# A change to a kernel

A Trainium2 kernel in Tile for eight cores. Each change is traced through the code before it is run; then its result is given, and at the end why.

## The reference

~~~python
import numpy as np
import jax
import jax.numpy as jnp
def _softmax(x, axis=-1):
    return jax.nn.softmax(x, axis=axis)
def _gelu(x):
    return jax.nn.gelu(x, approximate=True)
def _silu(x):
    return jax.nn.silu(x)
def _sigmoid(x):
    return jax.nn.sigmoid(x)
def _layernorm(x, axis=-1, eps=1e-05):
    m = jnp.mean(x, axis=axis, keepdims=True)
    v = jnp.var(x, axis=axis, keepdims=True)
    return (x - m) / jnp.sqrt(v + eps)
def _scatter_add(tgt, idx, src, axis=0):
    return tgt.at[idx].add(src)
def _segment_sum(src, seg, n):
    return jax.ops.segment_sum(src, seg, n)
kernel_name = 'mk_flamingo_gated_d1_seqx_r4_2f8323'
def setup_float32(seed: int=0):
    np.random.seed(seed)
    _w = jnp.asarray
    def _rec_inputs():
        import jax
        import jax.numpy as jnp
        _rk = jax.random.key(0)
        x = -7.109e-05 + 0.9999 * jax.random.normal(jax.random.fold_in(_rk, 1), (16, 128, 1024), jnp.float32)
        _lenS = 128 - jax.random.randint(jax.random.fold_in(_rk, 7), (16,), 0, max(1, 128 // 4) + 1, jnp.int32)
        _lenS2 = 128 - jax.random.randint(jax.random.fold_in(_rk, 8), (16,), 0, max(1, 128 // 4) + 1, jnp.int32)
        _ctx_4096P = jax.random.normal(jax.random.fold_in(_rk, 11), (16, 16, 1024), jnp.float32)
        _ctx_4096c = jax.random.dirichlet(jax.random.fold_in(_rk, 511), 0.3 * jnp.ones((16,), jnp.float32), (16, 128))
        _ctx_4096t = jnp.einsum('bsk,bkd->bsd', _ctx_4096c, _ctx_4096P)
        _ctx_4096t = _ctx_4096t * jax.lax.rsqrt(jnp.mean(jnp.square(_ctx_4096t)) + 1e-12) * 0.953939
        ctx_4096 = -2.6191e-05 + 0.999952 * (_ctx_4096t + 0.3 * jax.random.normal(jax.random.fold_in(_rk, 611), (16, 128, 1024), jnp.float32))
        _g = jax.random.normal(jax.random.fold_in(_rk, 9001), (2, 1), jnp.float32)
        _g = jnp.sign(_g) * jnp.maximum(jnp.abs(_g), 1.0) + (_g == 0) * 1.0
        g_xattn = _g[0]
        g_ffn = _g[1]
        return (x, ctx_4096, g_xattn, g_ffn)
    x, ctx_4096, g_xattn, g_ffn = _rec_inputs()
    def _L0_xattn_setup():
        import jax, jax.numpy as jnp
        import numpy as np
        TEXT_DIM = 1024
        FEATURE_DIM = 1024
        def _xavier_uniform(key, shape):
            fan_in, fan_out = (shape[1], shape[0])
            limit = float(np.sqrt(6.0 / (fan_in + fan_out)))
            return jax.random.uniform(key, shape, jnp.float32, -limit, limit)
        key = jax.random.key(0)
        k1, k2, k3, k4 = jax.random.split(key, 4)
        text = jax.random.normal(k1, (8, 512, TEXT_DIM), jnp.float32)
        features = jax.random.normal(k2, (8, 144, FEATURE_DIM), jnp.float32)
        Wq = _xavier_uniform(k3, (FEATURE_DIM, TEXT_DIM))
        bq = jnp.zeros((FEATURE_DIM,), jnp.float32)
        Wk = _xavier_uniform(k4, (FEATURE_DIM, FEATURE_DIM))
        bk = jnp.zeros((FEATURE_DIM,), jnp.float32)
        return {'text': text, 'features': features, 'Wq': Wq, 'bq': bq, 'Wk': Wk, 'bk': bk}
    _L0_xattn_all = _L0_xattn_setup()
    _L0_xattn_in = {k: v for k, v in _L0_xattn_all.items() if k in ('Wq', 'bq', 'Wk', 'bk')}
    del _L0_xattn_all
    def _L0_ffn_setup():
        import jax, jax.numpy as jnp
        import numpy as np
        IN_F = 1024
        OUT_F = 1024
        RANK = 8
        NUM_EXPERTS = 64
        TOP_K = 16
        ROUTER_DIM = 16
        ALPHA = 32
        SCALING = ALPHA / TOP_K
        BOTTLENECK = NUM_EXPERTS * RANK
        key = jax.random.key(0)
        ks = jax.random.split(key, 5)
        x = jax.random.normal(ks[0], (4, 1024, IN_F), dtype=jnp.float32)
        bound_a = float(np.sqrt(6.0 / IN_F))
        A_w = jax.random.uniform(ks[1], (BOTTLENECK, IN_F), jnp.float32, -bound_a, bound_a)
        B_w = jax.random.normal(ks[2], (OUT_F, BOTTLENECK), dtype=jnp.float32) * 0.02
        Wq_w = jax.random.normal(ks[3], (ROUTER_DIM, IN_F), dtype=jnp.float32) * 0.02
        keys = jax.random.normal(ks[4], (NUM_EXPERTS, ROUTER_DIM), dtype=jnp.float32) * 0.01
        return {'x': x, 'A_w': A_w, 'B_w': B_w, 'Wq_w': Wq_w, 'keys': keys}
    _L0_ffn_all = _L0_ffn_setup()
    _L0_ffn_in = {k: v for k, v in _L0_ffn_all.items() if k in ('A_w', 'B_w', 'Wq_w', 'keys')}
    del _L0_ffn_all
    return {'x': x, 'ctx_4096': ctx_4096, 'g_xattn': g_xattn, 'g_ffn': g_ffn, 'L0_xattn_Wq': _L0_xattn_in['Wq'], 'L0_xattn_bq': _L0_xattn_in['bq'], 'L0_xattn_Wk': _L0_xattn_in['Wk'], 'L0_xattn_bk': _L0_xattn_in['bk'], 'L0_ffn_A_w': _L0_ffn_in['A_w'], 'L0_ffn_B_w': _L0_ffn_in['B_w'], 'L0_ffn_Wq_w': _L0_ffn_in['Wq_w'], 'L0_ffn_keys': _L0_ffn_in['keys']}
def reference_float32(x, ctx_4096, g_xattn, g_ffn, L0_xattn_Wq, L0_xattn_bq, L0_xattn_Wk, L0_xattn_bk, L0_ffn_A_w, L0_ffn_B_w, L0_ffn_Wq_w, L0_ffn_keys):
    import jax
    import jax.numpy as jnp
    def _L0_xattn_ref(text, features, Wq, bq, Wk, bk):
        import jax, jax.numpy as jnp
        import numpy as np
        TEXT_DIM = 1024
        FEATURE_DIM = 1024
        def _xavier_uniform(key, shape):
            fan_in, fan_out = (shape[1], shape[0])
            limit = float(np.sqrt(6.0 / (fan_in + fan_out)))
            return jax.random.uniform(key, shape, jnp.float32, -limit, limit)
        Q = jnp.einsum('btx,dx->btd', text, Wq) + bq
        K = jnp.einsum('bpx,dx->bpd', features, Wk) + bk
        scale = 1.0 / jnp.sqrt(jnp.asarray(K.shape[-1], K.dtype))
        scores = jnp.einsum('btd,bpd->btp', Q, K) * scale
        attn = jax.nn.softmax(scores, axis=-1)
        attended = jnp.einsum('btp,bpd->btd', attn, features)
        return attended
    def _L0_ffn_ref(x, A_w, B_w, Wq_w, keys):
        import jax, jax.numpy as jnp
        import numpy as np
        IN_F = 1024
        OUT_F = 1024
        RANK = 8
        NUM_EXPERTS = 64
        TOP_K = 16
        ROUTER_DIM = 16
        ALPHA = 32
        SCALING = ALPHA / TOP_K
        BOTTLENECK = NUM_EXPERTS * RANK
        q = jnp.einsum('bsd,rd->bsr', x, Wq_w)
        scores = jnp.einsum('bsr,er->bse', q, keys)
        top_vals, top_idx = jax.lax.top_k(scores, TOP_K)
        top_w = jax.nn.softmax(top_vals, axis=-1)
        gate = jnp.sum(jax.nn.one_hot(top_idx, NUM_EXPERTS, dtype=top_w.dtype) * top_w[..., None], axis=-2)
        z = jnp.einsum('bsd,nd->bsn', x, A_w)
        z = z.reshape(*z.shape[:-1], NUM_EXPERTS, RANK)
        z_gated = (z * gate[..., None]).reshape(*z.shape[:-2], BOTTLENECK)
        out = jnp.einsum('bsn,on->bso', z_gated, B_w) * SCALING
        return out
    x = x + jnp.tanh(g_xattn[0]) * _L0_xattn_ref(_layernorm(x, axis=-1), ctx_4096, L0_xattn_Wq, L0_xattn_bq, L0_xattn_Wk, L0_xattn_bk)
    x = x + jnp.tanh(g_ffn[0]) * _L0_ffn_ref(_layernorm(x, axis=-1), L0_ffn_A_w, L0_ffn_B_w, L0_ffn_Wq_w, L0_ffn_keys)
    return x
_drawn_inputs = setup_float32
def setup_float32(seed=0):
    import zlib
    import numpy as np
    out = dict(_drawn_inputs(seed))
    spreads = {'L0_xattn_bq': (0.0, 0.52), 'L0_xattn_bk': (0.0, 0.8)}
    factors = {}
    for name, (base, spread) in spreads.items():
        noise = np.random.default_rng([zlib.crc32(name.encode()), seed]).standard_normal(out[name].shape)
        drawn = base * np.exp(spread * noise) if base else spread * noise
        out[name] = jnp.asarray(drawn.astype(out[name].dtype))
    for name, factor in factors.items():
        out[name] = (out[name] * factor).astype(out[name].dtype)
    return out
def setup_inputs():
    return {k: jnp.asarray(v).astype(jnp.bfloat16) for k, v in setup_float32(0).items()}
def reference(**inputs):
    out = reference_float32(**{k: v.astype(jnp.float32) for k, v in inputs.items()})
    return jax.tree.map(lambda v: v.astype(jnp.bfloat16), out)
~~~

## The kernel

This version passes the check below.

~~~python
import concourse.bass as bass
from concourse import mybir
from concourse.libnrt import (
    PhysicalAddress,
    get_dma_mask_from_physical,
    logical_to_physical_core_id,
)
from concourse.masks import make_identity
BF = mybir.dt.bfloat16
F32 = mybir.dt.float32
AF = mybir.ActivationFunctionType
OP = mybir.AluOpType
AX = mybir.AxisListType
EPS = 1e-5
NEG = -3.0e38
ALL8 = ("core_a", "core_b", "hbm")
def input_shard_spec():
    return {
        "x": (ALL8, None, None),
        "ctx_4096": (ALL8, None, None),
        "L0_xattn_Wq": (None, ("core_a", "core_b")),
        "L0_xattn_Wk": (None, "hbm"),
        "L0_ffn_A_w": (ALL8, None),
        "L0_ffn_B_w": (ALL8, None),
    }
def _to_rank0(arm):
    rank = arm.logical % 8
    me = int(arm) % 128
    dst = logical_to_physical_core_id(arm.logical - rank, arm.node_id_4, trn_type="TRN2")
    pa = PhysicalAddress.from_phys(dst)
    return rank, pa, get_dma_mask_from_physical(me, dst)
def kernel(tc, ins, outs):
    nc = tc.nc
    x, ctx = ins["x"], ins["ctx_4096"]
    Wq, Wk = ins["L0_xattn_Wq"], ins["L0_xattn_Wk"]
    bq = ins["L0_xattn_bq"]
    A, B = ins["L0_ffn_A_w"], ins["L0_ffn_B_w"]
    Wr, keys = ins["L0_ffn_Wq_w"], ins["L0_ffn_keys"]
    gx, gf = ins["g_xattn"], ins["g_ffn"]
    out = outs[0]
    GROUPS = [list(range(8))]
    PIECES = ((0, 0, 512), (0, 512, 512), (1, 0, 256), (1, 512, 512), (1, 256, 256))
    HEAD = ((1, 2, 1), (2, 5, 2), (5, 7, 1), (3, 4, 1), (7, 8, 1))
    PART = ((1, 3, 1), (4, 7, 1), (3, 8, 4))
    TAIL = ((1, 2, 1), (2, 5, 2), (5, 7, 1), (3, 8, 4))
    RUNS = [[range(*g) for g in gs] for gs in (HEAD, HEAD, PART, TAIL, PART)]
    with (
        tc.sbuf_pool(name="main", bufs=1) as sb,
        tc.sbuf_pool(name="work", bufs=2) as wk,
        tc.psum_pool(name="ps", bufs=4) as ps,
        tc.psum_pool(name="acc", bufs=1) as pacc,
    ):
        m_cols = (128, 128, 256)
        mall = [sb.tile([128, 8, 2 * n + n // 128], BF, name=f"mall{j}") for j, n in enumerate(m_cols)]
        wall_a = sb.tile([128, 8, 512], BF, name="wall_a")
        wall_b = sb.tile([128, 8, 512], BF, name="wall_b")
        gat = [
            [sb.tile([128, len(g), PIECES[p][2]], BF, name=f"gat{p}_{g[0]}") for g in RUNS[p]] for p in range(5)
        ]
        wq_sb = sb.tile([128, 8, 256], BF, name="wq_sb")
        wk_sb = [sb.tile([128, 8, 256], BF, name=f"wk_sb{c}") for c in range(2)]
        bq_sb = sb.tile([128, 8], BF, name="bq_sb")
        xs = [sb.tile([128, 1024], BF, name=f"xs{b}") for b in range(2)]
        cs = [sb.tile([128, 1024], BF, name=f"cs{b}") for b in range(2)]
        a_sb = sb.tile([64, 1024], BF, name="a_sb")
        b_sb = sb.tile([128, 512], BF, name="b_sb")
        wr_sb = sb.tile([16, 1024], BF, name="wr_sb")
        key_sb = sb.tile([64, 16], BF, name="key_sb")
        g_sb = sb.tile([128, 2], BF, name="g_sb")
        wq_v = Wq.rearrange("(p k) c -> p k c", k=8)
        wk_v = Wk.rearrange("(p k) c -> p k c", k=8)
        k_lo, k_hi = slice(0, 4), slice(4, 8)
        nc.sync.dma_start(wk_sb[0][:, k_lo, :], wk_v[:, k_lo, 0:256])
        nc.scalar.dma_start(wq_sb[:, k_lo, :], wq_v[:, k_lo, :])
        nc.sync.dma_start(wk_sb[0][:, k_hi, :], wk_v[:, k_hi, 0:256])
        nc.scalar.dma_start(wq_sb[:, k_hi, :], wq_v[:, k_hi, :])
        nc.scalar.dma_start(bq_sb[:], bq.rearrange("(p k) -> p k", k=8))
        nc.sync.dma_start(xs[0][:], x[0])
        nc.sync.dma_start(wk_sb[1][:, k_lo, :], wk_v[:, k_lo, 256:512])
        nc.sync.dma_start(wk_sb[1][:, k_hi, :], wk_v[:, k_hi, 256:512])
        nc.sync.dma_start(xs[1][:], x[1])
        nc.scalar.preload_act_table_set("natural_log_exp_and_others")
        nc.sync.dma_start(wr_sb[:], Wr[:, :])
        nc.sync.dma_start(key_sb[:], keys[:, :])
        nc.sync.dma_start(g_sb[:, 0:1], gx[:].partition_broadcast(128))
        nc.sync.dma_start(g_sb[:, 1:2], gf[:].partition_broadcast(128))
        warm = sb.tile([128, 512], BF, name="warm")
        nc.vector.memset(warm[:], 0.0)
        eps_t = sb.tile([128, 1], F32, name="eps_t")
        nc.vector.memset(eps_t[:], EPS)
        ident = sb.tile([128, 128], BF, name="ident")
        make_identity(nc, ident[:])
        x2p = [[pacc.tile([128, 512], F32, name=f"x2_{b}{h}") for h in range(2)] for b in range(2)]
        with tc.collective(
            replica_groups=GROUPS,
            shared_outs=[t[:] for t in (*mall, wall_a, wall_b, *(t for g in gat for t in g))],
            sems=25,
        ) as cc:
            s_m, s_wa, s_wb = cc.sems[0:3], cc.sems[3], cc.sems[4]
            s_g = [cc.sems[5:10], cc.sems[10:15], cc.sems[15:18], cc.sems[18:22], cc.sems[22:25]]
            def clear_banks():
                for i in range(7):
                    b, h = divmod(i % 4, 2)
                    nc.tensor.matmul(x2p[b][h][:], warm[:, 0:128], warm[:], start=True, stop=True)
            def keep_warm(n):
                pw = ps.tile([128, 512], F32, name="pw", tag="ps")
                for _ in range(n):
                    nc.tensor.matmul(pw[:], warm[:, 0:128], warm[:], start=True, stop=True)
            def m_acc(c, i):
                return x2p[0][0][:, i * 256 : (i + 1) * 256] if c == 0 else x2p[1][i][:, 0:256]
            def m_mm(c, k0, k1):
                for k in range(k0, k1):
                    for i in range(2):
                        nc.tensor.matmul(
                            m_acc(c, i), wq_sb[:, k, i * 128 : (i + 1) * 128], wk_sb[c][:, k, :],
                            start=False, stop=(k == 7), skip_group_check=True,
                        )
            def m_send(j, between=()):
                c, n = (0, 128) if j < 2 else (1, 256)
                c0 = 128 * j if j < 2 else 0
                mine = sb.tile([128, 2 * n + n // 128], BF, name=f"mine{j}")
                if c == 0:
                    nc.scalar.copy(
                        mine[:, 0:256].rearrange("p (i n) -> p i n", i=2),
                        x2p[0][0][:].rearrange("p (i n) -> p i n", i=2)[:, :, c0 : c0 + 128],
                    )
                else:
                    for i in range(2):
                        nc.scalar.copy(mine[:, i * 256 : (i + 1) * 256], m_acc(c, i))
                for f in between:
                    f()
                pu = ps.tile([128, 2], F32, name=f"pu{j}", tag="ps")
                for y in range(n // 128):
                    for k in range(8):
                        nc.tensor.matmul(
                            pu[:, y : y + 1], wk_sb[c][:, k, c0 + y * 128 : c0 + (y + 1) * 128], bq_sb[:, k : k + 1],
                            start=(k == 0), stop=(k == 7),
                        )
                nc.scalar.mul(mine[:, 2 * n : 2 * n + n // 128], pu[:, 0 : n // 128], 1.0 / 32)
                inc = cc.remote_dma_broadcast_einops(mall[j][:], mine[:], remote_sem=s_m[j], repeat="R p f -> S p R f")
                cc.wait_inc(s_m[j], inc, acquire=[mall[j][:]])
            xnT = sb.tile([128, 8, 2, 128], BF, name="xnT")
            rstd1 = [sb.tile([128, 1], F32, name=f"rstd1_{b}") for b in range(2)]
            h1 = [sb.tile([128, 1], F32, name=f"hl_{b}") for b in range(2)]
            st1 = [sb.tile([128, 2, 6], F32, name=f"st{b}") for b in range(2)]
            mv1 = [sb.tile([128, 2], F32, name=f"mv{b}") for b in range(2)]
            xn = [sb.tile([128, 1024], BF, name=f"xn{b}") for b in range(2)]
            def ln1_stats(b, h):
                nc.vector.bn_stats(st1[b][:, h, :], xs[b][:, h * 512 : (h + 1) * 512])
            def ln1_rstd(b):
                nc.vector.bn_aggr(mv1[b][:], st1[b][:].rearrange("p a b -> p (a b)"))
                ln = wk.tile([128, 1], F32, name="ln")
                nc.scalar.activation(ln[:], mv1[b][:, 1:2], AF.Ln, bias=eps_t[:])
                nc.scalar.activation(rstd1[b][:], ln[:], AF.Exp, scale=-0.5)
                nc.scalar.mul(h1[b][:], ln[:], 0.5)
            def ln1_xn(b):
                nc.vector.tensor_scalar(xn[b][:], xs[b][:], mv1[b][:, 0:1], rstd1[b][:], OP.subtract, OP.mult)
            def xn_trans(b):
                px = [ps.tile([128, 4, 128], BF, name=f"px{j}", tag="ps") for j in range(2)]
                for k in range(8):
                    nc.tensor.transpose(px[k // 4][:, k % 4, :], xn[b][:, k * 128 : (k + 1) * 128], ident[:])
                nc.vector.tensor_copy(xnT[:, 0:4, b, :], px[0][:])
                (nc.vector.tensor_copy if b else nc.scalar.copy)(xnT[:, 4:8, b, :], px[1][:])
            wm_a = sb.tile([128, 512], BF, name="wm_a")
            wm_b = sb.tile([128, 512], BF, name="wm_b")
            asum = sb.tile([64, 1], F32, name="asum")
            ac = sb.tile([64, 1024], BF, name="ac")
            def a_sum():
                nc.scalar.activation(ac[:], a_sb[:], AF.Identity, accum_out=asum[:])
            def a_center():
                nc.vector.tensor_scalar(asum[:], asum[:], 1.0 / 1024, None, OP.mult)
                nc.vector.tensor_scalar(ac[:], a_sb[:], asum[:], None, OP.subtract)
            def a_share():
                pa = ps.tile([128, 8, 64], BF, name="pa", tag="ps")
                for k in range(8):
                    nc.tensor.transpose(pa[:, k, :], ac[:, k * 128 : (k + 1) * 128], ident[:64, :64])
                nc.vector.tensor_copy(wm_a[:], pa[:].rearrange("p k n -> p (k n)"))
                inc = cc.remote_dma_broadcast_einops(wall_a[:], wm_a[:], remote_sem=s_wa, repeat="R p f -> S p R f")
                cc.wait_inc(s_wa, inc, acquire=[wall_a[:]])
            def b_share():
                pb = ps.tile([128, 4, 128], BF, name="pb", tag="ps")
                for k in range(4):
                    nc.tensor.transpose(pb[:, k, :], b_sb[:, k * 128 : (k + 1) * 128], ident[:])
                nc.scalar.mul(wm_b[:], pb[:].rearrange("p k n -> p (k n)"), tg[:, 1:2])
            def b_send():
                inc = cc.remote_dma_broadcast_einops(wall_b[:], wm_b[:], remote_sem=s_wb, repeat="R p f -> S p R f")
                cc.wait_inc(s_wb, inc, acquire=[wall_b[:]])
            gT = sb.tile([128, 8, 256], BF, name="gT")
            uf = [sb.tile([128, 2, n // 128], F32, name=f"uf{j}") for j, n in enumerate(m_cols)]
            flip = [0]
            T = [dict(), dict()]
            def g_tile(h, yy, b, act=None, bank=None, k0=0, k1=8):
                j, y2 = (yy, 0) if yy < 2 else (2, yy - 2)
                fresh = bank is not None
                if fresh:
                    c0 = 256 + h * 128
                    pg = x2p[1][bank][:, c0 : c0 + 128]
                elif k0:
                    pg = T[b]["pg", h, yy]
                else:
                    pg = ps.tile([128, 128], F32, name="pg", tag="ps")[:]
                T[b]["pg", h, yy] = pg
                for k in range(k0, k1):
                    ab, i = divmod(k, 2)
                    c0 = i * m_cols[j] + y2 * 128
                    nc.tensor.matmul(
                        pg, mall[j][:, ab * 2 + h, c0 : c0 + 128], xnT[:, k, b, :],
                        start=(k == 0 and not fresh), stop=(k == 7), skip_group_check=fresh,
                    )
                if k1 < 8:
                    return
                dst = gT[:, h * 4 + yy, b * 128 : (b + 1) * 128]
                flip[0] ^= 1
                if act is not None:
                    flip[0] = act
                if flip[0]:
                    nc.scalar.activation(dst, pg, AF.Identity, bias=uf[j][:, h, y2 : y2 + 1], scale=1.0 / 32)
                else:
                    nc.vector.tensor_scalar(dst, pg, 1.0 / 32, uf[j][:, h, y2 : y2 + 1], OP.mult, OP.add)
            cT = sb.tile([128, 8, 2, 128], BF, name="cT")
            def c_trans(b, j):
                pc = ps.tile([128, 4, 128], BF, name=f"pc{j}", tag="ps")
                for k in range(4):
                    c0 = (4 * j + k) * 128
                    nc.tensor.transpose(pc[:, k, :], cs[b][:, c0 : c0 + 128], ident[:])
                T[b]["pc"] = pc
                if not (b and j):
                    c_evac(b, j)
            def c_evac(b, j):
                (nc.scalar.copy if j else nc.vector.tensor_copy)(cT[:, 4 * j : 4 * j + 4, b, :], T[b]["pc"][:])
            tg = sb.tile([128, 2], F32, name="tg")
            tgr = [sb.tile([128, 1], F32, name=f"tgr{b}") for b in range(2)]
            def gates():
                neg1 = sb.tile([128, 2], F32, name="neg1")
                nc.gpsimd.memset(neg1[:], -1.0)
                nc.gpsimd.tensor_scalar(tg[:], g_sb[:], 40.0, None, OP.min)
                nc.scalar.activation(tg[:], tg[:], AF.Exp, scale=2.0)
                nc.gpsimd.tensor_scalar(tg[:], tg[:], 1.0, None, OP.add)
                nc.gpsimd.tensor_tensor(tg[:], tg[:], neg1[:], OP.pow)
                nc.gpsimd.tensor_scalar(tg[:], tg[:], -2.0, 1.0, OP.mult, OP.add)
                for b in range(2):
                    nc.gpsimd.tensor_scalar(tgr[b][:], tg[:, 0:1], rstd1[b][:], None, OP.mult)
                nc.gpsimd.tensor_scalar(tg[:, 1:2], tg[:, 1:2], 2.0, None, OP.mult)
            rsum = sb.tile([16, 1], F32, name="rsum")
            wrc = sb.tile([16, 1024], BF, name="wrc")
            keyT = sb.tile([16, 64], BF, name="keyT")
            wrT = sb.tile([128, 8, 64], BF, name="wrT")
            def router_sum():
                nc.scalar.activation(wrc[:], wr_sb[:], AF.Identity, accum_out=rsum[:])
            def router_weights():
                nc.gpsimd.tensor_scalar(rsum[:], rsum[:], 1.0 / 1024, None, OP.mult)
                nc.gpsimd.tensor_scalar(wrc[:], wr_sb[:], rsum[:], None, OP.subtract)
            def router_keys_mm():
                T[0]["pk"] = pk = ps.tile([16, 64], BF, name="pk", tag="ps")
                nc.tensor.transpose(pk[:], key_sb[:], ident[:64, :64])
            def router_keys():
                nc.vector.tensor_copy(keyT[:], T[0]["pk"][:])
            def router_weights_mm():
                pr = ps.tile([128, 8, 64], F32, name="pr", tag="ps")
                for k in range(8):
                    nc.tensor.matmul(pr[:, k, :], wrc[:, k * 128 : (k + 1) * 128], keyT[:], start=True, stop=True)
                nc.scalar.copy(wrT[:], pr[:])
            def scores(b):
                d = T[b]
                d["pS"] = pS = ps.tile([128, 128], F32, name="pS", tag="ps")
                for k in range(8):
                    nc.tensor.matmul(
                        pS[:], gT[:, k, b * 128 : (b + 1) * 128], cT[:, k, b, :], start=(k == 0), stop=(k == 7)
                    )
            def row_max(b):
                T[b]["nmx"] = nmx = wk.tile([128, 1], F32, name="nmx")
                nc.vector.reduce_max(nmx[:], T[b]["pS"][:], axis=AX.X, negate=True)
            def softmax(b):
                d = T[b]
                nmx = d["nmx"]
                P = wk.tile([128, 128], BF, name="P")
                rs = wk.tile([128, 1], F32, name="rs")
                nc.scalar.activation(P[:], d["pS"][:], AF.Exp, bias=nmx[:], accum_out=rs[:])
                ri = wk.tile([128, 1], F32, name="ri")
                nc.vector.reciprocal(ri[:], rs[:])
                d["Pn"] = Pn = [wk.tile([128, 128], BF, name=f"Pn{j}") for j in range(2)]
                for j in (1, 0):
                    nc.vector.tensor_scalar(Pn[j][:], P[:], ri[:], tg[:, 0:1] if j else tgr[b][:], OP.mult, OP.mult)
            def x_part(b, h, eng):
                copy = nc.scalar.copy if eng == "act" else nc.vector.tensor_copy
                copy(x2p[b][h][:], xs[b][:, h * 512 : (h + 1) * 512])
            def p_trans(b):
                d = T[b]
                d["PT"] = PT = [wk.tile([128, 128], BF, name=f"PT{j}") for j in range(2)]
                for j in (1, 0):
                    pT = ps.tile([128, 128], BF, name="pT", tag="ps")
                    nc.tensor.transpose(pT[:], d["Pn"][j][:], ident[:])
                    nc.vector.tensor_copy(PT[j][:], pT[:])
            def y_bank():
                T[1]["py"] = py = ps.tile([128, 512], F32, name="py", tag="ps")
                nc.tensor.matmul(py[:], warm[:, 0:128], warm[:], start=True, stop=True)
            def y_acc(b, h):
                bank = x2p[1][h] if not b else (x2p[0][0] if h else T[1]["py"])
                return bank[:].rearrange("p (k t) -> p k t", k=4)
            def xn_part(b, h):
                nc.scalar.copy(y_acc(b, h), xnT[:, h * 4 : h * 4 + 4, b, :])
            def y_mm(b, h):
                d = T[b]
                if not h:
                    d["yT"] = wk.tile([128, 8, 128], BF, name="yT")
                pt = y_acc(b, h)
                for k in range(4):
                    c0 = (h * 4 + k) * 128
                    nc.tensor.matmul(
                        pt[:, k, :], cs[b][:, c0 : c0 + 128], d["PT"][0][:],
                        start=False, stop=True, skip_group_check=True,
                    )
                nc.scalar.copy(d["yT"][:, h * 4 : h * 4 + 4, :], pt)
            def x2_mm(b):
                for h in range(2):
                    nc.tensor.matmul(
                        x2p[b][h][:], T[b]["PT"][1][:], cs[b][:, h * 512 : (h + 1) * 512],
                        start=False, stop=True, skip_group_check=True,
                    )
            def stats2(b):
                d = T[b]
                st2 = wk.tile([128, 2, 6], F32, name="st2")
                for h in range(2):
                    nc.vector.bn_stats(st2[:, h, :], x2p[b][h][:])
                mv2 = wk.tile([128, 2], F32, name="mv2")
                ln2 = wk.tile([128, 1], F32, name="ln2")
                d["f"] = f = wk.tile([128, 1], F32, name="f")
                nc.vector.bn_aggr(mv2[:], st2[:].rearrange("p a b -> p (a b)"))
                nc.scalar.activation(ln2[:], mv2[:, 1:2], AF.Ln, bias=eps_t[:])
                nc.scalar.activation(f[:], ln2[:], AF.Exp, scale=-0.5, bias=h1[b][:])
            def ctx_router():
                pC = ps.tile([128, 64], F32, name="pC", tag="ps")
                for k in range(8):
                    nc.tensor.matmul(pC[:], cT[:, k, 1, :], wrT[:, k, :], start=(k == 0), stop=(k == 7))
                T[1]["cr"] = cr = sb.tile([128, 64], BF, name="cr")
                nc.scalar.copy(cr[:], pC[:])
            def x_router():
                T[1]["pR"] = pR = ps.tile([128, 64], F32, name="pR", tag="ps")[:]
                for k in range(8):
                    nc.tensor.matmul(
                        pR, xnT[:, k, 1, :], wrT[:, k, :], start=(k == 0), stop=False
                    )
            def p_router():
                nc.tensor.matmul(
                    T[1]["pR"], T[1]["PT"][0][:], T[1]["cr"][:], start=False, stop=True
                )
            def router_mm(b):
                d = T[b]
                pR = ps.tile([128, 64], F32, name="pR", tag="ps")[:]
                d["pR"] = pR
                for k in range(8):
                    nc.tensor.matmul(pR, d["yT"][:, k, :], wrT[:, k, :], start=(k == 0), stop=(k == 7))
            def top16(b):
                d = T[b]
                pR = d["pR"]
                m8 = wk.tile([128, 2, 8], F32, name="m8")
                r2 = wk.tile([128, 64], F32, name="r2")
                d["r3"] = r3 = wk.tile([128, 64], F32, name="r3")
                d["rm"] = rm = wk.tile([128, 64], F32, name="rm")
                nc.vector.max(m8[:, 0, :], pR)
                nc.vector.match_replace(r2[:], m8[:, 0, :], pR, NEG)
                nc.vector.tensor_scalar(rm[:], pR, m8[:, 0, 0:1], None, OP.subtract)
                nc.vector.max(m8[:, 1, :], r2[:])
                nc.vector.match_replace(r3[:], m8[:, 1, :], r2[:], NEG)
            def zmm(b, j, k0, k1):
                d = T[b]
                if not k0:
                    d[f"pz{j}"] = ps.tile([128, 32, 8], F32, name=f"pz{j}", tag="ps")
                for k in range(k0, k1):
                    nc.tensor.matmul(
                        d[f"pz{j}"][:].rearrange("p e r -> p (e r)"),
                        d["yT"][:, k, :], wall_a[:, 4 * j : 4 * j + 4, k * 64 : (k + 1) * 64],
                        start=(k == 0), stop=(k == 7),
                    )
            def gate_exp(b):
                d = T[b]
                d["e"] = e = wk.tile([128, 64], F32, name="e")
                nc.scalar.activation(e[:], d["rm"][:], AF.Exp, scale=d["f"][:])
            def gate(b):
                d = T[b]
                ge = wk.tile([128, 64], F32, name="ge")
                gs = wk.tile([128, 1], F32, name="gs")
                nc.vector.scalar_tensor_tensor(ge[:], d["r3"][:], -1.0e38, d["e"][:], OP.is_lt, OP.mult, accum_out=gs[:])
                gi = wk.tile([128, 1], F32, name="gi")
                nc.vector.reciprocal(gi[:], gs[:])
                nc.vector.tensor_scalar(ge[:], ge[:], d["f"][:], None, OP.mult)
                d["zg"] = zg = [wk.tile([128, 32, 8], BF, name=f"zg{j}") for j in range(2)]
                d["gi"], d["ge"] = gi, ge
            def gate_z(b, j):
                d = T[b]
                nc.vector.scalar_tensor_tensor(
                    d["zg"][j][:], d[f"pz{j}"][:], d["gi"][:],
                    d["ge"][:, 32 * j : 32 * j + 32].unsqueeze(2).to_broadcast([128, 32, 8]), OP.mult, OP.mult,
                )
            def gate_trans(b, j):
                d = T[b]
                d[f"zT{j}"] = zT = wk.tile([128, 2, 128], BF, name=f"zT{j}")
                pq = ps.tile([128, 2, 128], BF, name="pq", tag="ps")
                zf = d["zg"][j][:].rearrange("p e r -> p (e r)")
                for k in range(2):
                    nc.tensor.transpose(pq[:, k, :], zf[:, k * 128 : (k + 1) * 128], ident[:])
                (nc.vector.tensor_copy if j else nc.scalar.copy)(zT[:], pq[:])
            def out_mm(p, k0=0, k1=4):
                b, c0, n = PIECES[p]
                for k in range(k0, k1):
                    nc.tensor.matmul(
                        x2p[b][c0 // 512][:, c0 % 512 : c0 % 512 + n], T[b][f"zT{k // 2}"][:, k % 2, :],
                        wall_b[:, c0 // 128 : (c0 + n) // 128, k * 128 : (k + 1) * 128],
                        start=False, stop=(k == 3), skip_group_check=True,
                    )
            res = [sb.tile([128, 1024], BF, name=f"res{b}") for b in range(2)]
            def send(p, eng):
                b, c0, n = PIECES[p]
                r = res[b][:, c0 : c0 + n]
                copy = nc.scalar.copy if eng == "act" else nc.vector.tensor_copy
                copy(r, x2p[b][c0 // 512][:, c0 % 512 : c0 % 512 + n])
                for arm in tc.SwitchCoreId([mybir.EngineType.Pool]):
                    rank, pa_, mask = _to_rank0(arm)
                    if rank:
                        g = next(i for i, run in enumerate(RUNS[p]) if rank in run)
                        cc.remote_dma(
                            gat[p][g][:, RUNS[p][g].index(rank), :], r, remote_sem=s_g[p][g],
                            pid=pa_.pnc, routing_id=pa_.rid, dma_engine_mask=mask,
                        )
                    else:
                        for run, sem, t in zip(RUNS[p], s_g[p], gat[p]):
                            total = 0
                            for q in run:
                                src = logical_to_physical_core_id(arm.logical + q, arm.node_id_4, trn_type="TRN2")
                                total += bin(get_dma_mask_from_physical(src, int(arm) % 128)).count("1")
                            cc.wait_inc(sem, total, acquire=[t[:]])
            ov = out.rearrange("(r b) t d -> b t r d", b=2)
            def store_own(b, c0, n):
                (nc.scalar if b else nc.sync).dma_start(out[b][:, c0 : c0 + n], res[b][:, c0 : c0 + n])
            def store(p):
                b, c0, n = PIECES[p]
                for run, t in zip(RUNS[p], gat[p]):
                    nc.sync.dma_start(
                        ov[b, :, run[0] : run[-1] + 1 : run.step, c0 : c0 + n], t[:],
                        cond=(pid == 0), bounds_check="skip_entire_dma",
                    )
            L0 = ((0, 0), (1, 0), (0, 1), (1, 1))
            L1 = ((0, 2), (1, 2), (0, 3), (1, 3))
            with tc.manual_schedule():
                clear_banks()
                m_mm(0, 0, 8)
                ln1_stats(0, 0)
                ln1_stats(0, 1)
                m_send(0)
                m_send(1)
                nc.gpsimd.memset(a_sb[0:1, 0:1], 0.0)
                nc.sync.dma_start(a_sb[:], A[:, :])
                pid = nc.sync.partition_id()
                ln1_rstd(0)
                m_mm(1, 0, 8)
                ln1_xn(0)
                ln1_stats(1, 0)
                m_send(2, [lambda: xn_trans(0)])
                for b in range(2):
                    nc.gpsimd.memset(cs[b][0:1, 0:1], 0.0)
                    nc.sync.dma_start(cs[b][:], ctx[b])
                nc.gpsimd.memset(b_sb[0:1, 0:1], 0.0)
                nc.sync.dma_start(b_sb[:], B[:, :])
                nc.vector.tensor_copy(uf[0][:], mall[0][:, 0:2, 256:257])
                ln1_stats(1, 1)
                ln1_rstd(1)
                g_tile(*L0[0], 0, 0, None, 0, 4)
                g_tile(*L0[1], 0, 1, None, 0, 4)
                g_tile(*L0[0], 0, 0, None, 4, 8)
                nc.vector.tensor_copy(uf[1][:], mall[1][:, 0:2, 256:257])
                ln1_xn(1)
                g_tile(*L0[1], 0, 1, None, 4, 8)
                a_sum()
                g_tile(*L0[2], 0, 0)
                g_tile(*L0[3], 0, 1, None, 0, 4)
                xn_trans(1)
                g_tile(*L0[3], 0, 1, None, 4, 8)
                router_keys_mm()
                router_keys()
                a_center()
                gates()
                g_tile(*L0[0], 1, 0, 0)
                router_sum()
                xn_part(0, 0)
                router_weights()
                g_tile(*L0[1], 1, 0, 1)
                a_share()
                nc.vector.tensor_copy(uf[2][:], mall[2][:, 0:2, 512:514])
                x_part(0, 0, "dve")
                g_tile(*L1[0], 0, 0)
                xn_part(0, 1)
                g_tile(*L1[1], 0, 1)
                x_part(0, 1, "dve")
                g_tile(*L1[2], 0, 1)
                g_tile(*L1[3], 0, 0)
                c_trans(0, 0)
                c_trans(0, 1)
                b_share()
                b_send()
                g_tile(*L0[2], 1, 0, None, 0, 4)
                scores(0)
                row_max(0)
                g_tile(*L0[2], 1, 0, None, 4, 8)
                softmax(0)
                g_tile(*L0[3], 1, 1)
                router_weights_mm()
                g_tile(*L1[0], 1, 1)
                p_trans(0)
                c_trans(1, 0)
                x2_mm(0)
                y_mm(0, 0)
                y_mm(0, 1)
                stats2(0)
                g_tile(*L1[1], 1, 0)
                c_trans(1, 1)
                router_mm(0)
                top16(0)
                nc.vector.memset(x2p[1][1][:, 384:512], 0.0)
                zmm(0, 0, 0, 8)
                zmm(0, 1, 0, 8)
                gate_exp(0)
                c_evac(1, 1)
                x_part(1, 0, "act")
                gate(0)
                gate_z(0, 0)
                gate_z(0, 1)
                g_tile(*L1[2], 1, 1)
                g_tile(*L1[3], 1, 1, 1)
                gate_trans(0, 0)
                gate_trans(0, 1)
                x_part(1, 1, "act")
                scores(1)
                row_max(1)
                y_bank()
                softmax(1)
                xn_part(1, 0)
                ctx_router()
                out_mm(0)
                send(0, "act")
                store_own(0, 0, 512)
                store(0)
                xn_part(1, 1)
                p_trans(1)
                out_mm(1, 0, 1)
                x2_mm(1)
                y_mm(1, 0)
                x_router()
                p_router()
                y_mm(1, 1)
                stats2(1)
                out_mm(1, 1, 4)
                zmm(1, 0, 0, 8)
                top16(1)
                gate_exp(1)
                send(1, "act")
                store_own(0, 512, 512)
                store(1)
                gate(1)
                gate_z(1, 0)
                zmm(1, 1, 0, 8)
                gate_trans(1, 0)
                gate_z(1, 1)
                gate_trans(1, 1)
                out_mm(2, 0, 2)
                out_mm(4, 0, 2)
                out_mm(2, 2, 4)
                send(2, "act")
                store_own(1, 0, 256)
                out_mm(3)
                send(3, "act")
                store_own(1, 512, 512)
                out_mm(4, 2, 4)
                send(4, "dve")
                store_own(1, 256, 256)
                store(2)
                store(3)
                store(4)
~~~

## The check

Each version is built for the chip and then run in the instruction-level simulator with its race detector on. The run must end, and the outputs must be finite and agree with the reference within bounds. A version can fail by a data race, a semaphore race, a deadlock, NaN or inf, wrong values, a read of memory that it has not written, or a refusal by the build. The simulator fills memory that was never written with NaN and refuses most reads of bytes that still belong to an earlier tile. Tile gives a tile its slot at its first write; tiles of one tag take their slots in the order in which the code first writes them, while other ready work may be reordered; a deadlock over slots is found when the kernel is built.

## Change 1, to the kernel above

~~~diff
--- before.py
+++ after.py
@@ -80,10 +80,6 @@
         nc.sync.dma_start(wk_sb[1][:, k_hi, :], wk_v[:, k_hi, 256:512])
         nc.sync.dma_start(xs[1][:], x[1])
         nc.scalar.preload_act_table_set("natural_log_exp_and_others")
-        nc.sync.dma_start(wr_sb[:], Wr[:, :])
-        nc.sync.dma_start(key_sb[:], keys[:, :])
-        nc.sync.dma_start(g_sb[:, 0:1], gx[:].partition_broadcast(128))
-        nc.sync.dma_start(g_sb[:, 1:2], gf[:].partition_broadcast(128))
         warm = sb.tile([128, 512], BF, name="warm")
         nc.vector.memset(warm[:], 0.0)
         eps_t = sb.tile([128, 1], F32, name="eps_t")
@@ -448,7 +444,12 @@
                 ln1_stats(0, 1)
                 m_send(0)
                 m_send(1)
-                nc.gpsimd.memset(a_sb[0:1, 0:1], 0.0)
+                for t in (wr_sb, key_sb, g_sb, a_sb):
+                    nc.gpsimd.memset(t[0:1, 0:2], 0.0)
+                nc.sync.dma_start(wr_sb[:], Wr[:, :])
+                nc.sync.dma_start(key_sb[:], keys[:, :])
+                nc.sync.dma_start(g_sb[:, 0:1], gx[:].partition_broadcast(128))
+                nc.sync.dma_start(g_sb[:, 1:2], gf[:].partition_broadcast(128))
                 nc.sync.dma_start(a_sb[:], A[:, :])
                 pid = nc.sync.partition_id()
                 ln1_rstd(0)
@@ -464,14 +465,14 @@
                 nc.vector.tensor_copy(uf[0][:], mall[0][:, 0:2, 256:257])
                 ln1_stats(1, 1)
                 ln1_rstd(1)
-                g_tile(*L0[0], 0, 0, None, 0, 4)
-                g_tile(*L0[1], 0, 1, None, 0, 4)
-                g_tile(*L0[0], 0, 0, None, 4, 8)
                 nc.vector.tensor_copy(uf[1][:], mall[1][:, 0:2, 256:257])
                 ln1_xn(1)
-                g_tile(*L0[1], 0, 1, None, 4, 8)
+                g_tile(*L0[0], 0, 1, None, 0, 4)
+                g_tile(*L0[1], 0, 0, None, 0, 4)
+                g_tile(*L0[0], 0, 1, None, 4, 8)
+                g_tile(*L0[1], 0, 0, None, 4, 8)
+                g_tile(*L0[2], 0, 1)
                 a_sum()
-                g_tile(*L0[2], 0, 0)
                 g_tile(*L0[3], 0, 1, None, 0, 4)
                 xn_trans(1)
                 g_tile(*L0[3], 0, 1, None, 4, 8)
@@ -484,6 +485,7 @@
                 xn_part(0, 0)
                 router_weights()
                 g_tile(*L0[1], 1, 0, 1)
+                g_tile(*L0[2], 1, 0)
                 a_share()
                 nc.vector.tensor_copy(uf[2][:], mall[2][:, 0:2, 512:514])
                 x_part(0, 0, "dve")
@@ -497,35 +499,35 @@
                 c_trans(0, 1)
                 b_share()
                 b_send()
-                g_tile(*L0[2], 1, 0, None, 0, 4)
+                g_tile(*L0[3], 1, 0, None, 0, 4)
                 scores(0)
                 row_max(0)
-                g_tile(*L0[2], 1, 0, None, 4, 8)
+                g_tile(*L0[3], 1, 0, None, 4, 8)
                 softmax(0)
-                g_tile(*L0[3], 1, 1)
+                g_tile(*L1[0], 1, 1)
                 router_weights_mm()
-                g_tile(*L1[0], 1, 1)
+                c_trans(1, 0)
                 p_trans(0)
-                c_trans(1, 0)
+                g_tile(*L1[1], 1, 0, None, 0, 4)
                 x2_mm(0)
                 y_mm(0, 0)
                 y_mm(0, 1)
                 stats2(0)
-                g_tile(*L1[1], 1, 0)
-                c_trans(1, 1)
+                g_tile(*L1[1], 1, 0, None, 4, 8)
+                g_tile(*L1[2], 1, 1)
                 router_mm(0)
                 top16(0)
                 nc.vector.memset(x2p[1][1][:, 384:512], 0.0)
                 zmm(0, 0, 0, 8)
                 zmm(0, 1, 0, 8)
                 gate_exp(0)
-                c_evac(1, 1)
                 x_part(1, 0, "act")
                 gate(0)
                 gate_z(0, 0)
                 gate_z(0, 1)
-                g_tile(*L1[2], 1, 1)
                 g_tile(*L1[3], 1, 1, 1)
+                c_trans(1, 1)
+                c_evac(1, 1)
                 gate_trans(0, 0)
                 gate_trans(0, 1)
                 x_part(1, 1, "act")
~~~

### Trace

1. The hunks, in order.
   - Hunk 1 removes four `nc.sync.dma_start` loads (`wr_sb`, `key_sb`, both columns of `g_sb`) from the preamble.
   - Hunk 2 puts them back after `m_send(1)`, preceded by GpSimd memsets of `t[0:1, 0:2]` on `wr_sb`, `key_sb`, `g_sb`, `a_sb`.
   - Hunk 3 moves the `uf[1]` copy and `ln1_xn(1)` ahead of the first `g_tile`. It changes the `act` choice for three tiles and places `a_sum()` after L0[2].
   - Hunk 4 inserts `g_tile(*L0[2], 1, 0)` before `a_share()`.
   - Hunk 5 shifts the batch-1 G tiles, splits L0[3] and L1[1], moves `c_trans(1, 0)` before `p_trans(0)`, and puts `c_trans(1, 1)` with `c_evac(1, 1)` after L1[3]. It touches tag "ps" and x2p[1][1].

2. Are the new memsets legal, and do the loads still cover them? The shapes are [16,1024], [64,16], [128,2] and [64,1024], so `[0:1, 0:2]` is inside each. All are bf16 in SBUF, which GpSimd may write. The later DMAs overwrite the two elements: `wr_sb[:]`, `key_sb[:]` and `a_sb[:]` wholly, and `g_sb` by columns 0:1 and 1:2. Each column DMA overlaps one memset byte pair, so each gets its own write-after-write edge from Tile. No zero survives.

3. Does anything read those four tiles before the new place of the loads? Readers are `router_sum` and `router_weights` (`wr_sb`), `router_keys_mm` (`key_sb`), `gates` (`g_sb`), and `a_sum`/`a_center` (`a_sb`). All are called after `xn_trans(0)`, so after the loads in program order. `clear_banks`, `m_mm`, `m_send` and `ln1_stats` read only `warm`, `wq_sb`, `wk_sb`, `bq_sb` and `xs`. Every read therefore has a writer before it.

4. Can the sync queue now stall in a circle? The loads wait for memsets on GpSimd, which may stand behind the work of `m_send(0)` and `m_send(1)`. Those need `mine0`, `mine1` from ScalarE, PE products of `wq_sb` and `wk_sb`, and `bq_sb`. All of those loads were issued in the preamble, before any waiting sync DMA. `xs[1]` too is ahead in the sync queue. Even if the arrival wait sits on GpSimd, the peers' sends 0 and 1 depend on nothing after their own memsets. No cycle forms.

5. The `uf[1]` copy now stands on VectorE before the first G evacuation: `nc.vector.tensor_copy(uf[1][:], mall[1][:, 0:2, 256:257])`. It waits for all cores' second broadcast. Does any core's second broadcast need VectorE work behind that copy? `m_send(1)` uses `nc.scalar.copy`, PE matmuls and `nc.scalar.mul`; `m_send(2)` with `xn_trans(0)` uses VectorE copies that precede this one in the text. So the wait is met. The shape is unchanged: m_cols[1]=128, row 2*128+1=257, column 256.

6. `ln1_xn(1)` moved above the tiles: it reads `xs[1]`, `mv1[1]`, `rstd1[1]`, written in `ln1_rstd(1)` just above. `xn_trans(1)` still follows it.

7. Are the positional arguments right? The signature is `g_tile(h, yy, b, act, bank, k0, k1)`. `g_tile(*L0[0], 0, 1, None, 0, 4)` gives h=0, yy=0, b=0, act=1, no bank, k 0 to 3. The second half, `4, 8`, takes `T[0]["pg",0,0]` and has `stop` at k=7. For L0[1] the key is ("pg",1,0), distinct. `start` is true only at k=0, each in its own bank, so neither group clears the other's bits.

8. Does batch 1 still get all eight blocks of gT? Order: L0[0] (bank 0), L0[1] (bank 1), L0[2], L0[3] halves, L1[0], L1[1] halves, L1[2], L1[3] (bank 1). Indices h*4+yy: 0, 4, 1, 5, 2, 6, 3, 7. All precede `scores(1)`. L0[2] has yy=1, reads uf[1] and mall[1], already filled, and xnT of b=1, written by `xn_trans(1)` earlier. L1 tiles read uf[2], whose copy comes before them. Batch 0 likewise writes 0, 4, 1, 5, then 2, 6, 3, 7 before `scores(0)`.

9. Slots of tag "ps", four, counted by live tiles at each first write.
   - First pair: pg, pg = 2, falling to 0; L0[2] 1, then 0; L0[3] half 1, with px0, px1 = 3, then 0.
   - pk 1, 0; new L0[2] 1, 0; pa 1, 0; four L1 tiles one at a time; two pc; pb; 0.
   - L0[3] half 1, pS 2; its second half leaves pS = 1; softmax 0.
   - L1[0] 1, 0; pr (8*64*4 = 2048 bytes, one bank) 1, 0; pc 1, 0; each pT 1, 0, with its copy following at once.
   - L1[1] half 1, held across `x2_mm(0)`, both `y_mm` and `stats2(0)`, none of which takes a "ps" tile for b=0; second half 0.
   - L1[2] 1, 0; pR 1, 0 after `top16`; pz0, pz1 = 2, then 0; L1[3] takes none; pc 1, 0; each pq 1, 0; pS, py = 2.
   
   The peak in the changed stretch is 3, and every release lies before the next need. The later code starts from the same state: py live.

10. Does the split L1[1] suffer from matmuls between its halves? Those go to x2p[0][0], x2p[0][1], x2p[1][0], x2p[1][1], other banks, all with `start=False`. The Trainium skill's PSUM page states that a clearing matmul touches only its own bank and quadrants, so the partial sum of L1[1] stays.

11. L1[3] in x2p[1][1][:, 384:512]: the bank held y for batch 0, read by `nc.scalar.copy(d["yT"]...)` in `y_mm(0, 1)`, then `nc.vector.memset(x2p[1][1][:, 384:512], 0.0)`. The has-written bits were set by `clear_banks` (i=3 writes that bank) and no later `start=True` matmul hits it. So L1[3] adds onto zero. Its evacuation precedes `x_part(1, 1, "act")`, and Tile orders the engines on the bank.

12. `c_trans(1, 1)` and `c_evac`: `c_trans` skips the evacuation for b=1, j=1, and `c_evac(1, 1)` follows immediately, reading `T[1]["pc"]` set by that call. In between no other `c_trans(1, ...)` replaces the key. Readers of cT for b=1 are `scores(1)` and `ctx_router`, both later. `c_trans(1, 0)` needs `cs[1]`, loaded long before, and evacuates itself.

13. `flip` only chooses engines; both forms compute pg/32 + uf, on legal PSUM sources and SBUF targets.

14. Weighing: no data lost, no fifth live slot, no wait cycle found. The riskiest access is the moved `g_sb`/`wr_sb` load behind GpSimd work. It closes with `nc.gpsimd.memset(t[0:1, 0:2], 0.0)` being followed by the loads before any reader. The forecast is that the version passes.

Verdict before the run: it passes the check (chance of passing: 91 in 100).

### Result

The version passed the check.

## Why change 1 passed

A near version gave wrong values:

~~~text
AssertionError: relative error 5.697660e-02 > 2e-2
assert 0.05697660294628143 < 0.02
~~~

From that version to this one:

~~~diff
--- before.py
+++ after.py
@@ -468,13 +468,13 @@
                 nc.vector.tensor_copy(uf[1][:], mall[1][:, 0:2, 256:257])
                 ln1_xn(1)
-                g_tile(*L0[0], 0, 0, 1, 0, 4)
-                g_tile(*L0[1], 0, 1, 0, 0, 4)
-                g_tile(*L0[0], 0, 0, 1, 4, 8)
-                g_tile(*L0[1], 0, 1, 0, 4, 8)
-                g_tile(*L0[2], 0, 0, 1)
+                g_tile(*L0[0], 0, 1, None, 0, 4)
+                g_tile(*L0[1], 0, 0, None, 0, 4)
+                g_tile(*L0[0], 0, 1, None, 4, 8)
+                g_tile(*L0[1], 0, 0, None, 4, 8)
+                g_tile(*L0[2], 0, 1)
                 a_sum()
-                g_tile(*L0[3], 0, 1, 0, 0, 4)
+                g_tile(*L0[3], 0, 1, None, 0, 4)
                 xn_trans(1)
-                g_tile(*L0[3], 0, 1, 1, 4, 8)
+                g_tile(*L0[3], 0, 1, None, 4, 8)
                 router_keys_mm()
                 router_keys()
~~~

The place easiest to break is the bank argument of the batch-0 G tiles. `g_tile(h, yy, b, act=None, bank=None, k0=0, k1=8)` reads the third value after the unpacked pair as `bank`, so `g_tile(*L0[0], 0, 1, None, 0, 4)` means act 1 and no bank. The tile gets its own "ps" slot, with `start=(k == 0 and not fresh)` true at k=0, and the second half finds it through `T[b]["pg", h, yy]`.

The near version put 1 or 0 there. Then `fresh` holds, `start` is always false and the target is `x2p[1][bank][:, c0 : c0 + 128]`, with `c0 = 256 + h * 128`.
- L0[0] and L0[2] both use bank 1, columns 256 to 383, so L0[2] adds onto L0[0]'s sum.
- L0[3] puts k 0 to 3 in bank 0 and k 4 to 7 in bank 1, both at columns 384 to 511, and evacuates only the second.
- The k 4 to 7 sum left in bank 1 also enters batch 1's `g_tile(*L0[1], 1, 0, 1)`.

Three of 16 gT blocks are wrong but finite, which fits the printed relative error 5.697660e-02. The share of each block is not run. The rule comes from the code and the PSUM skill page: without a clearing first matmul, set bits mean add.

On a chip. No chip run of this version is shown, and a pass in the simulator leaves that open.

The trace in hindsight. The forecast was right. Step 7 decided it: each split tile keeps its own key and bank, and `start` is true only at k=0. Steps 8, 9 and 11 recount correctly: eight gT blocks per batch, a peak of three live "ps" tiles in the changed stretch, and `clear_banks` reaching `x2p[1][1]` at i=3.

Step 5 is off in one count: "uses VectorE copies" for `xn_trans(0)`; with b=0 there is one VectorE copy, and `px[1]` goes through `nc.scalar.copy`. Its conclusion stands. Step 6 reads as if `ln1_rstd(1)` wrote `xs[1]`; of these three it writes only `mv1[1]` and `rstd1[1]`, and `xs[1]` comes from the preamble's DMA. Step 3's list of what is read leaves out the PSUM tiles and `mine` that `m_send` reads; none of them is one of those four tiles, so its conclusion holds too.

Step 4 left open whether the arrival wait sits on GpSimd. By default `cc.wait_inc` executes nothing and later accesses to the acquired buffer wait.

To carry over. When a change reorders calls with positional optional arguments, bind every argument by hand and list the PSUM bank and columns of each call. With `start=False` and the bits set, two tiles on the same columns add up unless the columns are overwritten between them, and halves given different banks are never joined.
